# Layer-0 edge-feature split: the two subtractions move from VectorE to GpSimd, with a deeper `rest` buffer and re-staggered gather, copy and metadata loops

A Trainium2 kernel in raw Bass, reviewed for correctness before it was run.

## The reference

~~~python
import numpy as np
import jax
import jax.numpy as jnp
def _softmax(x, axis=-1):
    return jax.nn.softmax(x, axis=axis)
def _gelu(x):
    return jax.nn.gelu(x, approximate=True)
def _silu(x):
    return jax.nn.silu(x)
def _sigmoid(x):
    return jax.nn.sigmoid(x)
def _layernorm(x, axis=-1, eps=1e-05):
    m = jnp.mean(x, axis=axis, keepdims=True)
    v = jnp.var(x, axis=axis, keepdims=True)
    return (x - m) / jnp.sqrt(v + eps)
def _scatter_add(tgt, idx, src, axis=0):
    return tgt.at[idx].add(src)
def _segment_sum(src, seg, n):
    return jax.ops.segment_sum(src, seg, n)
kernel_name = 'mk_gnn_resnorm_d2_gnn_r16_c14c93'
def setup_inputs(seed: int=0):
    np.random.seed(seed)
    _w = jnp.asarray
    def _rec_inputs():
        import jax
        import jax.numpy as jnp
        _gk = jax.random.key(seed)
        x = -0.0009044 + 1 * jax.random.normal(jax.random.fold_in(_gk, 1), (6250, 16), jnp.float32)
        src = jax.random.randint(jax.random.fold_in(_gk, 2), (200000,), 0, 6250, jnp.int32)
        dst = jnp.minimum((6250 * jax.random.uniform(jax.random.fold_in(_gk, 3), (200000,)) ** 2.0).astype(jnp.int32), 99999)
        _o = jnp.argsort(dst, stable=True)
        src = src[_o]
        dst = dst[_o]
        edge_attr_16 = -3.57403e-05 + 0.999761 * jax.random.normal(jax.random.fold_in(_gk, 12), (200000, 16), jnp.float32)
        edge_attr_8 = -5.3897e-05 + 0.999841 * jax.random.normal(jax.random.fold_in(_gk, 13), (200000, 8), jnp.float32)
        node_vec1 = -0.00472126 + 0.997171 * jax.random.normal(jax.random.fold_in(_gk, 15), (6250, 1), jnp.float32)
        return (x, src, dst, edge_attr_16, edge_attr_8, node_vec1)
    x, src, dst, edge_attr_16, edge_attr_8, node_vec1 = _rec_inputs()
    def _L0_gnn_setup():
        import jax, jax.numpy as jnp
        import numpy as np
        N_NODES = 6250
        N_EDGES = 200000
        D_NODE = 16
        D_EDGE = 8
        D_HIDDEN = 16
        key = jax.random.key(seed)
        ks = jax.random.split(key, 8)
        node_features = jax.random.normal(ks[0], (N_NODES, D_NODE), dtype=jnp.float32)
        edge_attr_e3nn = jax.random.normal(ks[1], (N_EDGES, D_EDGE), dtype=jnp.float32)
        node_attr_scalar_raw = jax.random.normal(ks[2], (N_NODES, 1), dtype=jnp.float32)
        W_msg_tp = jax.random.normal(ks[3], (D_NODE, D_EDGE, D_HIDDEN), dtype=jnp.float32)
        W_msg_lin = jax.random.normal(ks[4], (D_HIDDEN, D_HIDDEN), dtype=jnp.float32)
        W_upd_tp = jax.random.normal(ks[5], (D_NODE, D_HIDDEN, D_HIDDEN), dtype=jnp.float32)
        W_upd_lin = jax.random.normal(ks[6], (D_HIDDEN, D_NODE), dtype=jnp.float32)
        edge_index = jax.random.randint(ks[7], (2, N_EDGES), 0, N_NODES, dtype=jnp.int64)
        return {'node_features': node_features, 'edge_attr_e3nn': edge_attr_e3nn, 'node_attr_scalar_raw': node_attr_scalar_raw, 'W_msg_tp': W_msg_tp, 'W_msg_lin': W_msg_lin, 'W_upd_tp': W_upd_tp, 'W_upd_lin': W_upd_lin, 'edge_index': edge_index}
    _L0_gnn_all = _L0_gnn_setup()
    _L0_gnn_in = {k: v for k, v in _L0_gnn_all.items() if k in ('W_msg_tp', 'W_msg_lin', 'W_upd_tp', 'W_upd_lin')}
    del _L0_gnn_all
    def _L1_gnn_setup():
        import jax, jax.numpy as jnp
        import numpy as np
        N_NODES = 1875
        N_EDGES = 18750
        IN_FEATS = 16
        OUT_FEATS = 16
        EDGE_DIM = 16
        key = jax.random.key(seed)
        ks = jax.random.split(key, 8)
        feat = jax.random.normal(ks[0], (N_NODES, IN_FEATS), dtype=jnp.float32)
        efeat = jax.random.normal(ks[1], (N_EDGES, EDGE_DIM), dtype=jnp.float32)
        W_msg = jax.random.normal(ks[2], (EDGE_DIM, IN_FEATS * OUT_FEATS), dtype=jnp.float32) * 0.1
        b_msg = jnp.zeros((IN_FEATS * OUT_FEATS,), dtype=jnp.float32)
        W_attn = jax.random.normal(ks[3], (EDGE_DIM, IN_FEATS * OUT_FEATS), dtype=jnp.float32) * 0.1
        b_attn = jnp.zeros((IN_FEATS * OUT_FEATS,), dtype=jnp.float32)
        src = jax.random.randint(ks[4], (N_EDGES,), 0, N_NODES, dtype=jnp.int32)
        dst = jax.random.randint(ks[5], (N_EDGES,), 0, N_NODES, dtype=jnp.int32)
        return {'feat': feat, 'efeat': efeat, 'W_msg': W_msg, 'b_msg': b_msg, 'W_attn': W_attn, 'b_attn': b_attn, 'src': src, 'dst': dst}
    _L1_gnn_all = _L1_gnn_setup()
    _L1_gnn_in = {k: v for k, v in _L1_gnn_all.items() if k in ('W_msg', 'b_msg', 'W_attn', 'b_attn')}
    del _L1_gnn_all
    return {'x': x, 'src': src, 'dst': dst, 'edge_attr_16': edge_attr_16, 'edge_attr_8': edge_attr_8, 'node_vec1': node_vec1, 'L0_gnn_W_msg_tp': _L0_gnn_in['W_msg_tp'], 'L0_gnn_W_msg_lin': _L0_gnn_in['W_msg_lin'], 'L0_gnn_W_upd_tp': _L0_gnn_in['W_upd_tp'], 'L0_gnn_W_upd_lin': _L0_gnn_in['W_upd_lin'], 'L1_gnn_W_msg': _L1_gnn_in['W_msg'], 'L1_gnn_b_msg': _L1_gnn_in['b_msg'], 'L1_gnn_W_attn': _L1_gnn_in['W_attn'], 'L1_gnn_b_attn': _L1_gnn_in['b_attn']}
def reference(x, src, dst, edge_attr_16, edge_attr_8, node_vec1, L0_gnn_W_msg_tp, L0_gnn_W_msg_lin, L0_gnn_W_upd_tp, L0_gnn_W_upd_lin, L1_gnn_W_msg, L1_gnn_b_msg, L1_gnn_W_attn, L1_gnn_b_attn):
    import jax
    import jax.numpy as jnp
    def _L0_gnn_ref(node_features, edge_attr_e3nn, node_attr_scalar_raw, W_msg_tp, W_msg_lin, W_upd_tp, W_upd_lin, edge_index):
        import jax, jax.numpy as jnp
        import numpy as np
        N_NODES = 6250
        N_EDGES = 200000
        D_NODE = 16
        D_EDGE = 8
        D_HIDDEN = 16
        n_nodes = node_features.shape[0]
        row = edge_index[0]
        col = edge_index[1]
        norm_msg_tp = 1.0 / np.float32(np.sqrt(D_NODE * D_EDGE))
        norm_upd_tp = 1.0 / np.float32(np.sqrt(D_NODE * D_HIDDEN))
        norm_lin = 1.0 / np.float32(np.sqrt(D_HIDDEN))
        x_j = node_features[col]
        m = jnp.einsum('ei,ej,ijh->eh', x_j, edge_attr_e3nn, W_msg_tp) * norm_msg_tp
        m = jax.nn.silu(m)
        m = m @ W_msg_lin * norm_lin
        agg = jax.ops.segment_sum(m, row, num_segments=n_nodes)
        u = jnp.einsum('ni,nh,ihk->nk', node_features, agg, W_upd_tp) * norm_upd_tp
        u = jax.nn.silu(u)
        u = u @ W_upd_lin * norm_lin
        return node_features + u
    def _L1_gnn_ref(feat, efeat, W_msg, b_msg, W_attn, b_attn, src, dst):
        import jax, jax.numpy as jnp
        import numpy as np
        N_NODES = 1875
        N_EDGES = 18750
        IN_FEATS = 16
        OUT_FEATS = 16
        EDGE_DIM = 16
        N, in_f = feat.shape
        E = efeat.shape[0]
        w_m = (efeat @ W_msg + b_msg).reshape(E, in_f, -1)
        w_a = (efeat @ W_attn + b_attn).reshape(E, in_f, -1)
        h_src = feat[src][:, :, None]
        e1 = w_m * h_src
        e2 = w_a * h_src
        seg_max = jax.ops.segment_max(e2, dst, num_segments=N)
        ex = jnp.exp(e2 - seg_max[dst])
        denom = jax.ops.segment_sum(ex, dst, num_segments=N)
        attn = ex / denom[dst]
        ft = jax.ops.segment_sum(e1 * attn, dst, num_segments=N)
        return ft.sum(axis=1)
    edge_index = jnp.stack([src, dst])
    x = _layernorm(x + _L0_gnn_ref(x, edge_attr_8, node_vec1, L0_gnn_W_msg_tp, L0_gnn_W_msg_lin, L0_gnn_W_upd_tp, L0_gnn_W_upd_lin, edge_index), axis=-1)
    x = _layernorm(x + _L1_gnn_ref(x, edge_attr_16, L1_gnn_W_msg, L1_gnn_b_msg, L1_gnn_W_attn, L1_gnn_b_attn, src, dst), axis=-1)
    return x
_drawn_inputs = setup_inputs
def setup_inputs(seed=0):
    import zlib
    import numpy as np
    out = dict(_drawn_inputs(seed))
    spreads = {'L1_gnn_b_msg': (0.0, 0.1), 'L1_gnn_b_attn': (0.0, 0.1)}
    factors = {}
    for name, (base, spread) in spreads.items():
        noise = np.random.default_rng([zlib.crc32(name.encode()), seed]).standard_normal(out[name].shape)
        drawn = base * np.exp(spread * noise) if base else spread * noise
        out[name] = jnp.asarray(drawn.astype(out[name].dtype))
    for name, factor in factors.items():
        out[name] = (out[name] * factor).astype(out[name].dtype)
    return out
~~~

## The kernel before

This version passed the check below.

Parts that the change does not touch are left out, as marked.

~~~python
from contextlib import ExitStack
import concourse.bass as bass
from concourse import mybir
F32 = mybir.dt.float32
F16 = mybir.dt.float16
BF16 = mybir.dt.bfloat16
I32 = mybir.dt.int32
ALU = mybir.AluOpType
ACT = mybir.ActivationFunctionType
AX = mybir.AxisListType.X
N = 6250
E = 200000
D = 16
DE = 8
P = 125
CH = E // P
J = 8
LANES = 128
B4 = 4
ROW8, ROW16 = 1000, 2000
WORDS = 3
LO = 8
HI = -(-N // LO)
NB = -(-HI // 128)
NG = NB * LO
NPAD = NB * 128 * LO
HIP = NB * 128
C = D * D
BIG = 1.0e38
SMP = 8
SBL = CH // SMP
PL = 128
TN = -(-N // PL)
RN = 10
NEAR = 5
GP = 128
G4 = 4
NTB = 5
NT = 214
GT = 2 * NT
U = 8
MW = 15
KS = 99
EW = 51
HI3, MID2, LOW1, ONE1 = 0, 3 * D, 5 * D, 6 * D
EMPTY, NEUTRAL = GP * GT, GP * GT + 1
ROWS = GP * GT + 2
SKIP = ROWS
assert GP * GT * G4 >= E + (G4 - 1) * N and J == 2 * G4
EPS = 1e-5
FULL = N // (128 * LO)
REST = (N - FULL * 128 * LO) // LO
LAST = N - FULL * 128 * LO - REST * LO
CUT = 512
SAMPLE_STEP = 9
SEARCHES = (TN + 1) // RN
assert SEARCHES * RN == TN + 1 and PL * TN >= N and CH % SMP == 0
BLOCK_STEP = SAMPLE_STEP + 2
TOTAL_STEP = BLOCK_STEP + TN + 1 + 7
PAY_STEP = TOTAL_STEP + 6
FILL_STEP = PAY_STEP + 5
OVER_STEP = FILL_STEP + 2
KEY_STEP = OVER_STEP + 1 + 4 + 4 + 1 + 2 + 2
GROUP_STEPS = KEY_STEP + 6
def gnn(nc, x, src, dst, ea16, ea8, node_vec1, Wmt, Wml, Wut, Wul, Wm, bm, Wa, ba, out):
    ctx = ExitStack()
    with ctx:
        def sb(name, shape, dt=F32):
            return ctx.enter_context(nc.sbuf_tensor(name, shape, dt))
        def sem(name):
            return ctx.enter_context(nc.semaphore(name))
        btab = nc.dram_tensor("btab", (NPAD, DE * D), F32, kind="Internal").ap()
        x1tab = nc.dram_tensor("x1tab", (NPAD, D), F32, kind="Internal").ap()
        smax = nc.dram_tensor("smax", (ROWS, C), F32, kind="Internal").ap()
        ssum = nc.dram_tensor("ssum", (ROWS, 2 * C), F32, kind="Internal").ap()
        lasttab = nc.dram_tensor("lasttab", (NPAD,), I32, kind="Internal").ap()
        stab = nc.dram_tensor("stab", (G4 + E + G4, WORDS), I32, kind="Internal").ap()
        tab8 = nc.dram_tensor("tab8", (G4 + E + G4, DE), F32, kind="Internal").ap()
        tab16 = nc.dram_tensor("tab16", (G4 + E + G4, D), F32, kind="Internal").ap()
        etab = nc.dram_tensor("etab", (GP, NT, J * EW), I32, kind="Internal").ap()
        meta1 = nc.dram_tensor("meta1", (GP, NT, MW), I32, kind="Internal").ap()
        gtab = nc.dram_tensor("gtab", (GP * GT, 4), F32, kind="Internal").ap()
# ... lines 83 to 128 left out
        def gsb(name, shape, dt=F32):
            return groups.enter_context(nc.sbuf_tensor(name, shape, dt))
# ... lines 131 to 147 left out
        pg = groups.enter_context(nc.psum_tensor("pg", [128, 2, CUT], F32))
# ... lines 149 to 156 left out
        with ExitStack() as st:
            def tsb(name, shape, dt=F32):
                return st.enter_context(nc.sbuf_tensor(name, shape, dt))
# ... lines 160 to 198 left out
            pt = st.enter_context(nc.psum_tensor("pt", [128, 2, CUT], F32))
            pb = st.enter_context(nc.psum_tensor("pb", [128, 2, 2, CUT], F32))
            block = st.enter_context(nc.Block())
            @block.sync
            def _(sp):
                sp.dma_start(smpi[:, :], dst.rearrange("(p a e) -> p a e", p=P, a=SMP)[:, :, 0], allow_slow_non_contiguous=True).then_inc(sample_in, 16)
                sp.dma_start(srci[:, :], src.rearrange("(p e) -> p e", p=P)).then_inc(index_in, 16)
                sp.wait_ge(consts_made, 12)
# ... lines 207 to 291 left out
            def _(v):
# ... lines 293 to 302 left out
                note(v.tensor_reduce(lanes_at[:, :], not_over[:, :, :], AX, ALU.add))
                note(v.tensor_tensor(lane_of[:, :, :], not_over[:, :, 0:PL], not_over[:, :, 1:PL + 1], ALU.subtract))
                v.wait_ge(g_step, count[0])
                link(v, v.scalar_tensor_tensor(out=within[:, :], in0=lanes_at[:, :], scalar=-float(TN), in1=smp[:, :],
                                               op0=ALU.mult, op1=ALU.add))
                link(v, v.tensor_tensor(under[:, :, :], bound[:, PL + 1:].unsqueeze(1).to_broadcast([P, SMP, TN + 1]),
                                        within[:, :].unsqueeze(2).to_broadcast([P, SMP, TN + 1]), ALU.is_gt))
                assert count[0] == SAMPLE_STEP
                v.wait_ge(consts_made, 4)
# ... lines 312 to 338 left out
                deg, num, run, has, final, lastg = (ngf[:, i, :] for i in range(6))
                link(v, v.tensor_tensor(deg, first[:, 1:], first[:, 0:TN], ALU.subtract))
                link(v, v.tensor_scalar(deg, deg, float(G4 - 1), None, ALU.add))
                link(v, v.tensor_copy(ngi[:, :], deg))
# ... lines 343 to 347 left out
                v.tensor_scalar(has, num, 0.0, None, ALU.is_gt)
                link(v, v.tensor_tensor(deg, run, num, ALU.subtract))
                v.wait_ge(g_pe, 2)
                link(v, v.tensor_copy(base[0:PL, 0:1], pg[0:PL, 1, 0:1]))
# ... lines 352 to 375 left out
                v.wait_ge(w_step, 1)
                v.tensor_tensor(w1r[:, :], w1f, w1p[:, 0, :], ALU.subtract).then_inc(w_step, 1)
                v.wait_ge(w_step, 2)
                v.tensor_copy(w1p[:, 1, :], w1r[:, :]).then_inc(w_step, 1)
                v.wait_ge(w_step, 3)
                v.tensor_tensor(w1r[:, :], w1r[:, :], w1p[:, 1, :], ALU.subtract).then_inc(w_step, 1)
                v.wait_ge(w_step, 4)
                v.tensor_copy(w1p[:, 2, :], w1r[:, :]).then_inc(w_step, 1)
            @block.tensor
            def _(pe):
# ... lines 386 to 400 left out
                for s in range(NG // 4):
# ... lines 402 to 404 left out
                    for r in range(4):
                        ins = pe.matmul(pb[:, (s // 2) % 2, s % 2, r * 128:(r + 1) * 128], xt[:, 4 * s + r, :], w0t[:, :],
                                        start=True, stop=True)
                    ins.then_inc(b_made, 1)
                pe.wait_ge(g_step, TOTAL_STEP)
                pe.matmul(pg[:, 1, 0:1], tri[0:PL, :], ngf[:, 2, TN - 1:TN], start=True, stop=True).then_inc(g_pe, 1)
            @block.scalar
            def _(act):
# ... lines 413 to 428 left out
                              ea8.rearrange("(q e) c -> q (e c)", e=ROW8 // DE)).then_inc(tables_in, 16)
                act.dma_start(tab16[G4:G4 + E, :].rearrange("(q e) c -> q (e c)", e=ROW16 // D),
                              ea16.rearrange("(q e) c -> q (e c)", e=ROW16 // D)).then_inc(tables_in, 16)
        with ExitStack() as st:
            def tsb(name, shape, dt=F32):
                return st.enter_context(nc.sbuf_tensor(name, shape, dt))
            mt = tsb("mt", [LANES, B4, MW], I32)
            hl = tsb("hl", [LANES, B4, J, WORDS], I32)
            hi = tsb("hi", [LANES, B4, J])
            e8 = tsb("e8", [LANES, B4, J, DE])
            e16 = tsb("e16", [LANES, B4, J, D])
            joined = tsb("joined", [LANES, B4, J, EW], I32)
            rest = tsb("rest", [LANES, 2, J, D])
            bg = tsb("bg", [LANES, B4, 2, D * DE])
            z = tsb("z", [LANES, 2, J, D, DE])
            msg = tsb("msg", [LANES, 2, J, D])
            sact = tsb("sact", [LANES, 2, J, D])
            s1 = tsb("s1", [LANES, 2, J, D], BF16)
            s2 = tsb("s2", [LANES, 2, J, D], BF16)
            s3 = tsb("s3", [LANES, 2, J, D], BF16)
            res = tsb("res", [LANES, 2, J, D])
            ohl = tsb("ohl", [LANES, 2, J, LO], BF16)
            stt = tsb("stt", [LANES, 2, 3, J, LO, D], BF16)
            ohh = tsb("ohh", [LANES, 2, J, HI], BF16)
            zb = tsb("zb", [LANES, CUT], BF16)
            fixed = tsb("fixed", [1, 2, 3 * C])
            ohx = tsb("ohx", [LANES, 2, J, LO, D], BF16)
            pagg = st.enter_context(nc.psum_tensor("pagg", [128, 2, CUT], F32))
            words_in = [sem(f"l0_words_in{h}") for h in range(B4)]
# ... lines 458 to 461 left out
            ones_made = sem("l0_ones_made")
            high_split = sem("l0_high_split")
            rest_split = sem("l0_rest_split")
            mid_split = sem("l0_mid_split")
            low_split = sem("l0_low_split")
            join_out = [sem(f"l0_join_out{h}") for h in range(B4)]
            z_done = sem("l0_z_done")
            msg_done = sem("l0_msg_done")
            hi_done = sem("l0_hi_done")
            act_done = sem("l0_act_done")
            res_done = sem("l0_res_done")
# ... lines 473 to 484 left out
            G = J // G4
            WINDOW, MASKS0, NODES0 = 0, 4, 13
            def steps(eng, body):
                for n in range(B4):
                    body(n, n, 0)
                with eng.Fori(1, NT // B4) as t:
                    for c in range(B4):
                        body(B4 * t + c, c, t)
                for n in range(NT // B4 * B4, NT):
                    body(n, n % B4, n // B4)
            def split(h, lo, hi):
                return joined[:, h, :, 0:EW - 1].bitcast(BF16)[:, :, lo:hi]
            @block.sync
            def _(sp):
                def load(k, c):
                    sp.dma_start(mt[:, c, :], meta1.rearrange("p t c -> p (t c)")[:, bass.ds(k * MW, MW)]).then_inc(meta_in[c], 16)
                def load_after(k, c):
                    sp.wait_ge(rest_split, k + 1)
                    sp.nop(nofuse=True)
                    load(k + B4, c)
                def store(k, c):
                    sp.wait_ge(low_split, k + 1)
                    sp.nop(nofuse=True)
                    sp.dma_start(etab.rearrange("p t c -> p (t c)")[:, bass.ds(k * J * EW, J * EW)],
                                 joined[:, c, :, :].rearrange("p j c -> p (j c)")).then_inc(join_out[c], 16)
                sp.wait_ge(gtab_out, 16 * TN)
                sp.dma_start(gt[:, :, :].rearrange("p t c -> p (t c)"),
                             gtab.rearrange("(p t) c -> p (t c)", p=GP)).then_inc(gtab_in, 16)
                sp.wait_ge(rows_made, 4)
                for r in range(2):
# ... lines 515 to 522 left out
                for n in range(1, B4):
                    load_after(n, n)
                    store(n - 1, n - 1)
                with sp.Fori(1, NT // B4 - 1) as t:
                    for c in range(B4):
                        load_after(B4 * t + c, c)
                        store(B4 * t + c - 1, (c - 1) % B4)
                for n in range(NT // B4 * B4 - B4, NT):
                    if n + B4 < NT:
                        load_after(n, n % B4)
                    store(n - 1, (n - 1) % B4)
                store(NT - 1, (NT - 1) % B4)
                for c in range(B4):
                    sp.wait_ge(join_out[c], 16 + 16 * ((NT + 3 - c) // B4))
                sp.wait_ge(table_cleared, 64)
            @block.gpsimd
            def _(g):
                g.memset(fixed[:, :, :], 0.0).then_inc(rows_made, 1)
                g.wait_ge(rows_made, 1)
                g.memset(fixed[:, 0, C:3 * C].rearrange("p (i a o) -> p i a o", i=D, a=2)[:, :, 0, :], 1.0).then_inc(rows_made, 1)
                g.memset(fixed[:, 1, 0:C], -BIG).then_inc(rows_made, 1)
                g.memset(fixed[:, 0, 0:C], 0.0).then_inc(rows_made, 1)
                g.wait_ge(tables_in, 32)
                def gather(k, c, t):
                    at = lambda w: bass.IndirectOffsetOnAxis(ap=mt[:, c, w:w + 1], axis=0)
                    g.wait_ge(meta_in[c], 16 * (t + 1))
                    if not isinstance(t, int) or t > 0:
                        g.wait_ge(z_done, 2 * (k - B4 + 1))
                        g.nop(nofuse=True)
                    for h in range(G):
                        g.indirect_dma_start(bg[:, c, h, :], None, btab, at(NODES0 + h)).then_inc(gathered[c], 16)
                    g.indirect_dma_start(e8[:, c, :, :].rearrange("p j c -> p (j c)"), None, tab8, at(WINDOW)).then_inc(gathered[c], 16)
                    if not isinstance(t, int) or t > 0:
                        g.wait_ge(ohl_done, k - B4 + 1)
                        g.nop(nofuse=True)
                        g.wait_ge(src_kept, k - B4 + 1)
                        g.nop(nofuse=True)
                    g.indirect_dma_start(hl[:, c, :, :].rearrange("p j c -> p (j c)"), None, stab, at(WINDOW)).then_inc(words_in[c], 16)
                    if not isinstance(t, int) or t > 0:
                        g.wait_ge(rest_split, k - B4 + 1)
                        g.nop(nofuse=True)
                    g.indirect_dma_start(e16[:, c, :, :].rearrange("p j c -> p (j c)"), None, tab16, at(WINDOW)).then_inc(features_in[c], 16)
                steps(g, gather)
            @block.vector
            def _(v):
                v.memset(zb[:, :], 0.0).then_inc(zeroed, 1)
                for h in range(B4):
                    v.memset(split(h, ONE1, 2 * (EW - 1)), 1.0).then_inc(ones_made, 1)
                v.sem_inc(used, 2)
                def group_words():
                    v.wait_ge(gtab_in, 16)
                    for f in range(4):
                        note(v.tensor_tensor_scan(fill[:, f, :], gt[:, :, f], gt[:, :, f], -1.0, ALU.max, ALU.max))
                    v.wait_ge(g_step, count[0])
                    link(v, v.tensor_copy(prep[:, :], fill[:, :, GT - 1]))
# ... lines 578 to 590 left out
                    mask = lambda lo, n: m1[:, :, lo:lo + n].bitcast(F32)
                    link(v, v.tensor_tensor(aa, grp[:, :], gfirst, ALU.subtract))
                    link(v, v.scalar_tensor_tensor(out=aa, in0=aa, scalar=float(G4), in1=begin, op0=ALU.mult, op1=ALU.add))
                    by_pair = lambda t: t.rearrange("p (t g) -> p t g", g=2)
# ... lines 595 to 597 left out
                    link(v, v.tensor_scalar(by_pair(lowest)[:, :, 0], by_pair(lowest)[:, :, 1], -float(G4), None, ALU.add))
                    v.tensor_tensor(d1, aa, lowest, ALU.subtract)
                    link(v, v.tensor_tensor(d2, end, lowest, ALU.subtract))
                    slot = iota_lo[:, 0:G4].unsqueeze(1).to_broadcast([GP, GT, G4])
                    v.tensor_tensor(va[:, :, :], slot, d1.unsqueeze(2).to_broadcast([GP, GT, G4]), ALU.is_ge)
                    link(v, v.tensor_tensor(vb[:, :, :], slot, d2.unsqueeze(2).to_broadcast([GP, GT, G4]), ALU.is_lt))
                    link(v, v.tensor_tensor(va[:, :, :], va[:, :, :], vb[:, :, :], ALU.mult))
                    v.tensor_scalar(mask(4, J), va[:, :, :].rearrange("p (t g) j -> p t (g j)", g=2), 3 * BIG, -3 * BIG, ALU.mult, ALU.add)
# ... lines 606 to 615 left out
                    assert count[0] == KEY_STEP
                    v.tensor_tensor(ends[:, 6:7], ends[:, 0:1], ends[:, 1:2], ALU.is_equal)
                    link(v, v.tensor_reduce(ends[:, 3:4], d1, AX, ALU.add))
                    link(v, v.tensor_scalar(ends[:, 3:4], ends[:, 3:4], iota_p[:, 0:1], -1.0, ALU.add, ALU.add))
                    v.tensor_scalar(ends[:, 5:6], ends[:, 3:4], -1.0, float(NEUTRAL), ALU.mult, ALU.add)
                    link(v, v.tensor_scalar(iota_p[:, 1:2], iota_p[:, 0:1], float(GT - 1), None, ALU.add))
                    link(v, v.scalar_tensor_tensor(out=ends[:, 5:6], in0=ends[:, 5:6], scalar=ends[:, 6:7], in1=ends[:, 3:4],
                                                op0=ALU.mult, op1=ALU.add))
                    link(v, v.tensor_copy(hrow[:, :], ends[:, 5:6]))
                    v.wait_ge(g_pe, 5)
                    link(v, v.tensor_scalar(ends[:, 2:3], pg[:, 0, 0:1], -1.0, None, ALU.add))
                    assert count[0] == GROUP_STEPS, count[0]
                def rest_of(k, c):
                    v.wait_ge(high_split, k + 1)
                    v.tensor_tensor(rest[:, c % 2, :, :], e16[:, c, :, :], split(c, HI3, HI3 + D), ALU.subtract).then_inc(rest_split, 1)
                def lowest_of(k, c):
                    v.wait_ge(mid_split, k + 1)
                    v.tensor_tensor(split(c, LOW1, LOW1 + D), rest[:, c % 2, :, :], split(c, MID2, MID2 + D), ALU.subtract).then_inc(low_split, 1)
                def messages(k, c, t):
                    h = c % 2
                    v.wait_ge(gathered[c], 16 * (G + 1) * (t + 1))
                    for g in range(G):
                        these = slice(g * G4, (g + 1) * G4)
                        v.tensor_tensor(z[:, h, these, :, :],
                                        bg[:, c, g, :].rearrange("p (h j) -> p h j", h=D).unsqueeze(1).to_broadcast([LANES, G4, D, DE]),
                                        e8[:, c, these, :].unsqueeze(2).to_broadcast([LANES, G4, D, DE]), ALU.mult).then_inc(z_done, 1)
                    v.wait_ge(words_in[c], 16 * (t + 1))
                    v.wait_ge(meta_in[c], 16 * (t + 1))
                    hilo = hl[:, c, :, :].bitcast(F32)
                    v.tensor_tensor(hi[:, c, :], hilo[:, :, 0], mt[:, c, MASKS0:MASKS0 + J].bitcast(F32), ALU.add).then_inc(hi_done, 1)
                    v.wait_ge(z_done, 2 * k + 2)
                    v.tensor_reduce(msg[:, h, :, :], z[:, h, :, :, :], AX, ALU.add).then_inc(msg_done, 1)
                    v.tensor_tensor(ohl[:, h, :, :], iota_lo[0:LANES, :].unsqueeze(1).to_broadcast([LANES, J, LO]),
                                    hilo[:, :, 1].unsqueeze(2).to_broadcast([LANES, J, LO]), ALU.is_equal).then_inc(ohl_done, 1)
                def stationaries(k, c):
                    h = c % 2
                    v.wait_ge(used, k + 1)
                    v.wait_ge(act_done, 2 * k + 2)
                    v.tensor_tensor(res[:, h, :, :], sact[:, h, :, :], s1[:, h, :, :], ALU.subtract).then_inc(res_done, 1)
                    rest_of(k, c)
                    v.wait_ge(hi_done, k + 1)
                    for i in range(J):
                        v.tensor_scalar(ohh[:, h, i, :], iota_hi[0:LANES, :], hi[:, c, i:i + 1], None,
                                        ALU.is_equal).then_inc(ohh_done, 1)
                        if i == 0:
                            v.wait_ge(res_done, k + 1)
                            v.tensor_copy(s2[:, h, :, :], res[:, h, :, :]).then_inc(s2_done, 1)
                        if i == 2:
                            v.wait_ge(s2_done, k + 1)
                            v.tensor_tensor(s3[:, h, :, :], res[:, h, :, :], s2[:, h, :, :], ALU.subtract).then_inc(s3_done, 1)
                            lowest_of(k, c)
                        if i == 1:
                            v.wait_ge(ohx_done, k + 1)
                        if i in (3, 4, 5):
                            part = (s1, s2, s3)[i - 3]
                            if i == 5:
                                v.wait_ge(s3_done, k + 1)
                            v.tensor_tensor(stt[:, h, i - 3, :, :, :],
                                            part[:, h, :, :].unsqueeze(2).to_broadcast([LANES, J, LO, D]),
                                            ohx[:, h, :, :, :],
                                            ALU.mult).then_inc(stt_done, 1)
                group_words()
                messages(0, 0, 0)
                with v.Fori(0, NT // B4) as t:
                    for c in range(B4):
                        messages(B4 * t + c + 1, (c + 1) % B4, t + (c + 1) // B4)
                        stationaries(B4 * t + c, c)
                for k in range(NT // B4 * B4, NT):
                    if k + 1 < NT:
                        messages(k + 1, (k + 1) % B4, (k + 1) // B4)
                    stationaries(k, k % B4)
                v.memset(aggt[:, HI:HIP], 0.0)
                v.wait_ge(summed, 1)
                v.tensor_copy(aggt[:, 0:CUT], pagg[:, 0, :]).then_inc(agg_copied, 1)
                v.tensor_copy(aggt[:, CUT:HI], pagg[:, 1, 0:HI - CUT]).then_inc(agg_copied, 1)
            @block.scalar
            def _(act):
                for h in range(B4):
                    act.sem_inc(join_out[h], 16)
                act.wait_ge(ones_made, B4)
                def middle(k, c):
                    act.wait_ge(rest_split, k + 1)
                    act.copy(split(c, MID2, LOW1).rearrange("p j (a c) -> p j a c", a=2),
                             rest[:, c % 2, :, :].unsqueeze(2).to_broadcast([LANES, J, 2, D])).then_inc(mid_split, 1)
                def one_tile(k, c, t):
                    h = c % 2
                    act.wait_ge(join_out[c], 16 * (t + 1))
                    act.wait_ge(words_in[c], 16 * (t + 1))
                    act.copy(joined[:, c, :, EW - 1], hl[:, c, :, 2]).then_inc(src_kept, 1)
                    act.wait_ge(features_in[c], 16 * (t + 1))
                    act.copy(split(c, HI3, MID2).rearrange("p j (a c) -> p j a c", a=3),
                             e16[:, c, :, :].unsqueeze(2).to_broadcast([LANES, J, 3, D])).then_inc(high_split, 1)
                    act.wait_ge(ohl_done, k + 1)
                    act.copy(ohx[:, h, :, :, :], ohl[:, h, :, :].unsqueeze(3).to_broadcast([LANES, J, LO, D])).then_inc(ohx_done, 1)
                    act.wait_ge(msg_done, k + 1)
                    act.activation(sact[:, h, :, :], msg[:, h, :, :], ACT.Silu, scale=float((D * DE) ** -0.5)).then_inc(act_done, 1)
                    act.activation(s1[:, h, :, :], msg[:, h, :, :], ACT.Silu, scale=float((D * DE) ** -0.5)).then_inc(act_done, 1)
                    middle(k, c)
                with act.Fori(0, NT // B4) as t:
                    for c in range(B4):
                        one_tile(B4 * t + c, c, t)
                for n in range(NT // B4 * B4, NT):
                    one_tile(n, n % B4, n // B4)
            @block.tensor
            def _(pe):
                pe.wait_ge(zeroed, 1)
                pe.matmul(pagg[:, 0, :], zb[:, 0:128], zb[:, :], start=True, stop=False, skip_group_check=True)
                pe.matmul(pagg[:, 1, 0:HI - CUT], zb[:, 0:128], zb[:, 0:HI - CUT], start=True, stop=False, skip_group_check=True)
                pe.wait_ge(g_step, FILL_STEP)
                pe.transpose(pg[0:4, 0, 0:128], prep[:, :], ident[:, :]).then_inc(g_pe, 1)
                pe.wait_ge(g_step, OVER_STEP)
                pe.transpose(pg[:, 1, 0:4], pre[:, 1, :], ident[0:4, 0:4]).then_inc(g_pe, 1)
                pe.wait_ge(g_step, KEY_STEP)
                pe.matmul(pg[:, 0, 0:1], shift[:, :], ends[:, 4:5], start=True, stop=True).then_inc(g_pe, 1)
                def one_tile(k, c, t):
                    h = c % 2
                    pe.wait_ge(stt_done, 3 * k + 3)
                    pe.wait_ge(ohh_done, J * k + J)
                    for i in range(J):
                        for a in range(3):
                            w = stt[:, h, a, i, :, :].rearrange("p l c -> p (l c)")
                            pe.matmul(pagg[:, 0, :], w, ohh[:, h, i, 0:CUT], start=False, stop=False, skip_group_check=True)
                            ins = pe.matmul(pagg[:, 1, 0:HI - CUT], w, ohh[:, h, i, CUT:HI], start=False, stop=False,
                                            skip_group_check=True)
                    ins.then_inc(used, 1)
                steps(pe, one_tile)
                pe.matmul(pagg[:, 0, :], zb[:, 0:128], zb[:, :], start=False, stop=True, skip_group_check=True)
                pe.matmul(pagg[:, 1, 0:HI - CUT], zb[:, 0:128], zb[:, 0:HI - CUT], start=False, stop=True,
                          skip_group_check=True).then_inc(summed, 1)
        groups.close()
        def layer_norm(v, step, base):
# ... lines 747 to 750 left out
            v.wait_ge(step, base + 2)
            v.tensor_tensor(a(yc), a(y), stat[:, 1, :].unsqueeze(2).to_broadcast([128, NG, D]), ALU.subtract).then_inc(step, 1)
            v.wait_ge(step, base + 3)
            v.tensor_tensor(a(y), a(yc), a(yc), ALU.mult).then_inc(step, 1)
# ... lines 755 to 759 left out
        def layer_norm_end(v, step, base, root):
# ... lines 761 to 763 left out
            v.wait_ge(step, base + 1)
            v.tensor_tensor(a(y), a(yc), stat[:, 0, :].unsqueeze(2).to_broadcast([128, NG, D]), ALU.mult).then_inc(step, 1)
            return base + 2
        with ExitStack() as st:
            def tsb(name, shape, dt=F32):
                return st.enter_context(nc.sbuf_tensor(name, shape, dt))
# ... lines 770 to 774 left out
            pa = st.enter_context(nc.psum_tensor("pa", [128, 2, CUT], F32))
            pc = st.enter_context(nc.psum_tensor("pc", [128, 2, CUT], F32))
            pu = st.enter_context(nc.psum_tensor("pu", [128, 2, CUT], F32))
            pv = st.enter_context(nc.psum_tensor("pv", [128, 2, CUT], F32))
# ... lines 779 to 793 left out
            def _(pe):
                for b in range(NB):
                    ins = pe.matmul(bank(pa, b), aggt[:, b * 128:(b + 1) * 128], wlin[:, :], start=True, stop=True)
                ins.then_inc(agg_made, 1)
                for s in range(NG // 2):
                    if s >= 2:
                        pe.wait_ge(prod_done, s - 1)
                    for r in range(2):
                        ins = pe.matmul(pc[:, s % 2, r * C:(r + 1) * C], xt[:, 2 * s + r, :], wu[0:D, :], start=True, stop=True)
                    ins.then_inc(c_made, 1)
                pe.wait_ge(us_done, 1)
# ... lines 805 to 808 left out
                for b in range(NB):
                    ins = pe.matmul(bank(pv, b), ut[:, b, :], wul[:, :], start=True, stop=True)
                ins.then_inc(v_made, 1)
            @block.vector
            def _(v):
# ... lines 814 to 821 left out
                for s in range(NG // 2):
# ... lines 823 to 825 left out
                    v.tensor_tensor(prod[:, s % 2, :, :, :], pc[:, s % 2, :].rearrange("p (r h k) -> p r h k", r=2, h=D),
                                    ag[:, 2 * s:2 * s + 2, :].unsqueeze(3).to_broadcast([128, 2, D, D]),
                                    ALU.mult).then_inc(prod_done, 1)
                    v.wait_ge(prod_done, s + 1)
# ... lines 830 to 853 left out
        with ExitStack() as st:
            def tsb(name, shape, dt=F32):
                return st.enter_context(nc.sbuf_tensor(name, shape, dt))
# ... lines 857 to 865 left out
            pt = st.enter_context(nc.psum_tensor("pt1", [128, J, 128], BF16))
            gap = st.enter_context(nc.psum_tensor("gap", [128, C], F32))
            pw = st.enter_context(nc.psum_tensor("pw", [128, 4, CUT], F32))
            ps = st.enter_context(nc.psum_tensor("ps", [128, 2, CUT], F32))
# ... lines 870 to 893 left out
            H = J // 2
            MS = 5
            FIRST_NEG, SECOND_NEG, KEEP, MASKS, FORGET = 1, 2, 3, 4, 12
# ... lines 897 to 917 left out
            def _(sp):
# ... lines 919 to 943 left out
                for q in range(4):
                    sp.wait_ge(stored[q], 32 * ((NT + 3 - q) // 4))
            @block.gpsimd
            def _(g):
                g.memset(state[:, 3, :], 0.0).then_inc(primed, 1)
                g.wait_ge(primed, 1)
                def body(t, q):
                    if at := tile(t, q, 3):
                        n, b, r = at
                        g.wait_ge(tile_in[b], 32 * (r + 1))
                        wait(g, w_used, 2 + H * (n - 3) if not isinstance(n, int) or n >= 4 else 0)
                        wait(g, fourth_used, n - 3)
                        g.nop(nofuse=True)
# ... lines 957 to 1016 left out
            def _(pe):
# ... lines 1018 to 1021 left out
                def body(t, q):
                    def weigh(at, i):
# ... lines 1024 to 1028 left out
                        pe.matmul(pw[:, i % 4, :], et[:, b % 2, i, :], w99[:, :],
                                  start=True, stop=True).then_inc(w_made, 1)
                    def total(at, i):
                        n, b, r = at
# ... lines 1033 to 1059 left out
                    if now:
                        n, b, r = now
                        pe.wait_ge(chain, MS * n + 5)
                        pe.matmul(gap[:, :], nident[:, :], state[:, b % 4, 0:C], start=False, stop=True).then_inc(gap_done, 1)
                    if done:
                        n, b, r = done
# ... lines 1066 to 1081 left out
            def _(v):
# ... lines 1083 to 1123 left out
                def less_most(at, half):
# ... lines 1125 to 1127 left out
                    v.tensor_tensor(s, s, channels(state[:, b % 4, half * C:(half + 1) * C]).unsqueeze(1).to_broadcast([GP, H, D, D]),
                                    ALU.subtract).then_inc(less, 1)
                def products(at, half):
                    n, b, r = at
# ... lines 1132 to 1170 left out
        with ExitStack() as st:
            def tsb(name, shape, dt=F32):
                return st.enter_context(nc.sbuf_tensor(name, shape, dt))
# ... lines 1174 to 1196 left out
            pm = st.enter_context(nc.psum_tensor("pm", [128, 5, 4, 128], F32))
# ... lines 1198 to 1204 left out
            LAST_STEP = 22
# ... lines 1206 to 1219 left out
            FS = 7
# ... lines 1221 to 1286 left out
            def _(v):
                def sums_of_heads_and_tails():
# ... lines 1289 to 1301 left out
                    for s in range(2):
                        v.tensor_copy(both[:, s, :].rearrange("p (i a o) -> p i a o", i=D, a=2),
                                      ht[:, s, 0:C].rearrange("p (i o) -> p i o", i=D).unsqueeze(2).to_broadcast([GP, D, 2, D])).then_inc(m_beside, 1)
                    v.wait_ge(turned, 1)
                    n = 0
# ... lines 1307 to 1325 left out
                    v.tensor_tensor(wgt[:, :, :], cs[:, 0, :, :, :].rearrange("c f p s -> c f (p s)"), top[:, :, :],
                                    ALU.subtract).then_inc(step, 1)
                    v.wait_ge(step, 20)
                    v.tensor_tensor(dec[:, :, 1:], dec[:, :, 1:], top[:, :, 1:], ALU.subtract).then_inc(step, 1)
                def seq(a, f):
                    return cs[:, a, f, :, :].rearrange("c p s -> c (p s)")
# ... lines 1332 to 1344 left out
                def merged_features():
# ... lines 1346 to 1356 left out
                    v.wait_ge(m_step, 4)
                    v.tensor_tensor(ym[:, :, :], xm[:, :, :], mft[:, :, :], ALU.subtract).then_inc(m_step, 1)
                    v.wait_ge(m_step, 5)
                    v.tensor_reduce(mstat[:, 0, :], ym[:, :, :], AX, ALU.add).then_inc(m_step, 1)
                    v.wait_ge(m_step, 6)
                    v.tensor_scalar(mstat[:, 1, :], mstat[:, 0, :], 1.0 / D, None, ALU.mult).then_inc(m_step, 1)
                    v.wait_ge(m_step, 7)
                    v.tensor_tensor(ymc[:, :, :], ym[:, :, :], mstat[:, 1, :].unsqueeze(2).to_broadcast([GP, 2, D]), ALU.subtract).then_inc(m_step, 1)
                    v.wait_ge(m_step, 8)
                    v.tensor_tensor(ym[:, :, :], ymc[:, :, :], ymc[:, :, :], ALU.mult).then_inc(m_step, 1)
# ... lines 1367 to 1370 left out
                def merged_end():
                    v.wait_ge(m_root, 1)
                    v.reciprocal(mstat[:, 0, :], mstat[:, 2, :]).then_inc(n_step, 1)
                    v.wait_ge(n_step, 1)
                    v.tensor_tensor(ym[:, :, :], ymc[:, :, :], mstat[:, 0, :].unsqueeze(2).to_broadcast([GP, 2, D]), ALU.mult).then_inc(m_step, 1)
                def features(b):
                    s, t = tab[:, b % NTB, :, 0, :], tab[:, b % NTB, :, 1, :]
# ... lines 1378 to 1407 left out
                v.wait_ge(f_step, FS * NB)
                v.tensor_tensor(y[:, :, :, :], y[:, :, :, :], ft[:, :, :, :], ALU.subtract).then_inc(n_step, 1)
                v.wait_ge(n_step, 2)
                base = layer_norm(v, n_step, 2)
# ... lines 1412 to 1439 left out
_INS = ['x', 'src', 'dst', 'edge_attr_16', 'edge_attr_8', 'node_vec1', 'L0_gnn_W_msg_tp', 'L0_gnn_W_msg_lin',
        'L0_gnn_W_upd_tp', 'L0_gnn_W_upd_lin', 'L1_gnn_W_msg', 'L1_gnn_b_msg', 'L1_gnn_W_attn', 'L1_gnn_b_attn']
_OUTS = [((N, D), 'float32')]
def kernel(**inputs):
# ... lines 1444 to 1449 left out
    for name in _INS:
        a = _np.ascontiguousarray(inputs[name])
        arrays[f"in_{name}_dram"] = a
        args.append(nc.dram_tensor(f"in_{name}_dram", a.shape, _mybir.dt.from_np(a.dtype), kind="ExternalInput").ap())
    for i, (shape, dtype) in enumerate(_OUTS):
        dt = _mybir.dt.from_np(_np.dtype(dtype))
        args.append(nc.dram_tensor(f"out_{i}_dram", shape, dt, kind="ExternalOutput").ap())
# ... lines 1457 to 1460 left out
~~~

## The change

The change takes the two subtractions that split edge features into three bf16 parts, `rest_of` and `lowest_of`, off the busy VectorE and runs them on GpSimd between gathers. GpSimd handles tile k-4's first remainder and tile k-5's last part while it prepares tile k. `rest` grows to `B4` slots, and ScalarE writes the middle part one tile late so that it rarely waits. Metadata reloads are now released by `hi_done` and `high_split` instead of `rest_split`.

~~~diff
--- before.py
+++ after.py
@@ -437,9 +437,9 @@
             hi = tsb("hi", [LANES, B4, J])
             e8 = tsb("e8", [LANES, B4, J, DE])
             e16 = tsb("e16", [LANES, B4, J, D])
             joined = tsb("joined", [LANES, B4, J, EW], I32)
-            rest = tsb("rest", [LANES, 2, J, D])
+            rest = tsb("rest", [LANES, B4, J, D])
             bg = tsb("bg", [LANES, B4, 2, D * DE])
             z = tsb("z", [LANES, 2, J, D, DE])
             msg = tsb("msg", [LANES, 2, J, D])
             sact = tsb("sact", [LANES, 2, J, D])
@@ -498,9 +498,11 @@
             def _(sp):
                 def load(k, c):
                     sp.dma_start(mt[:, c, :], meta1.rearrange("p t c -> p (t c)")[:, bass.ds(k * MW, MW)]).then_inc(meta_in[c], 16)
                 def load_after(k, c):
-                    sp.wait_ge(rest_split, k + 1)
+                    sp.wait_ge(hi_done, k + 1)
+                    sp.nop(nofuse=True)
+                    sp.wait_ge(high_split, k + 1)
                     sp.nop(nofuse=True)
                     load(k + B4, c)
                 def store(k, c):
                     sp.wait_ge(low_split, k + 1)
@@ -542,8 +544,16 @@
                 g.memset(fixed[:, 0, C:3 * C].rearrange("p (i a o) -> p i a o", i=D, a=2)[:, :, 0, :], 1.0).then_inc(rows_made, 1)
                 g.memset(fixed[:, 1, 0:C], -BIG).then_inc(rows_made, 1)
                 g.memset(fixed[:, 0, 0:C], 0.0).then_inc(rows_made, 1)
                 g.wait_ge(tables_in, 32)
+                def rest_of(k, c):
+                    g.wait_ge(high_split, k + 1)
+                    g.nop(nofuse=True)
+                    g.tensor_tensor(rest[:, c, :, :], e16[:, c, :, :], split(c, HI3, HI3 + D), ALU.subtract).then_inc(rest_split, 1)
+                def lowest_of(k, c):
+                    g.wait_ge(mid_split, k + 1)
+                    g.nop(nofuse=True)
+                    g.tensor_tensor(split(c, LOW1, LOW1 + D), rest[:, c, :, :], split(c, MID2, MID2 + D), ALU.subtract).then_inc(low_split, 1)
                 def gather(k, c, t):
                     at = lambda w: bass.IndirectOffsetOnAxis(ap=mt[:, c, w:w + 1], axis=0)
                     g.wait_ge(meta_in[c], 16 * (t + 1))
                     if not isinstance(t, int) or t > 0:
@@ -558,12 +568,25 @@
                         g.wait_ge(src_kept, k - B4 + 1)
                         g.nop(nofuse=True)
                     g.indirect_dma_start(hl[:, c, :, :].rearrange("p j c -> p (j c)"), None, stab, at(WINDOW)).then_inc(words_in[c], 16)
                     if not isinstance(t, int) or t > 0:
+                        if not isinstance(k, int) or k > B4:
+                            lowest_of(k - B4 - 1, (c + B4 - 1) % B4)
+                        rest_of(k - B4, c)
                         g.wait_ge(rest_split, k - B4 + 1)
                         g.nop(nofuse=True)
                     g.indirect_dma_start(e16[:, c, :, :].rearrange("p j c -> p (j c)"), None, tab16, at(WINDOW)).then_inc(features_in[c], 16)
-                steps(g, gather)
+                for n in range(2 * B4):
+                    gather(n, n % B4, n // B4)
+                with g.Fori(2, NT // B4) as t:
+                    for c in range(B4):
+                        gather(B4 * t + c, c, t)
+                for n in range(NT // B4 * B4, NT):
+                    gather(n, n % B4, n // B4)
+                for n in range(NT - B4, NT):
+                    lowest_of(n - 1, (n - 1) % B4)
+                    rest_of(n, n % B4)
+                lowest_of(NT - 1, (NT - 1) % B4)
             @block.vector
             def _(v):
                 v.memset(zb[:, :], 0.0).then_inc(zeroed, 1)
                 for h in range(B4):
@@ -624,14 +647,8 @@
                     link(v, v.tensor_copy(hrow[:, :], ends[:, 5:6]))
                     v.wait_ge(g_pe, 5)
                     link(v, v.tensor_scalar(ends[:, 2:3], pg[:, 0, 0:1], -1.0, None, ALU.add))
                     assert count[0] == GROUP_STEPS, count[0]
-                def rest_of(k, c):
-                    v.wait_ge(high_split, k + 1)
-                    v.tensor_tensor(rest[:, c % 2, :, :], e16[:, c, :, :], split(c, HI3, HI3 + D), ALU.subtract).then_inc(rest_split, 1)
-                def lowest_of(k, c):
-                    v.wait_ge(mid_split, k + 1)
-                    v.tensor_tensor(split(c, LOW1, LOW1 + D), rest[:, c % 2, :, :], split(c, MID2, MID2 + D), ALU.subtract).then_inc(low_split, 1)
                 def messages(k, c, t):
                     h = c % 2
                     v.wait_ge(gathered[c], 16 * (G + 1) * (t + 1))
                     for g in range(G):
@@ -651,9 +668,8 @@
                     h = c % 2
                     v.wait_ge(used, k + 1)
                     v.wait_ge(act_done, 2 * k + 2)
                     v.tensor_tensor(res[:, h, :, :], sact[:, h, :, :], s1[:, h, :, :], ALU.subtract).then_inc(res_done, 1)
-                    rest_of(k, c)
                     v.wait_ge(hi_done, k + 1)
                     for i in range(J):
                         v.tensor_scalar(ohh[:, h, i, :], iota_hi[0:LANES, :], hi[:, c, i:i + 1], None,
                                         ALU.is_equal).then_inc(ohh_done, 1)
@@ -662,9 +678,8 @@
                             v.tensor_copy(s2[:, h, :, :], res[:, h, :, :]).then_inc(s2_done, 1)
                         if i == 2:
                             v.wait_ge(s2_done, k + 1)
                             v.tensor_tensor(s3[:, h, :, :], res[:, h, :, :], s2[:, h, :, :], ALU.subtract).then_inc(s3_done, 1)
-                            lowest_of(k, c)
                         if i == 1:
                             v.wait_ge(ohx_done, k + 1)
                         if i in (3, 4, 5):
                             part = (s1, s2, s3)[i - 3]
@@ -695,9 +710,9 @@
                 act.wait_ge(ones_made, B4)
                 def middle(k, c):
                     act.wait_ge(rest_split, k + 1)
                     act.copy(split(c, MID2, LOW1).rearrange("p j (a c) -> p j a c", a=2),
-                             rest[:, c % 2, :, :].unsqueeze(2).to_broadcast([LANES, J, 2, D])).then_inc(mid_split, 1)
+                             rest[:, c, :, :].unsqueeze(2).to_broadcast([LANES, J, 2, D])).then_inc(mid_split, 1)
                 def one_tile(k, c, t):
                     h = c % 2
                     act.wait_ge(join_out[c], 16 * (t + 1))
                     act.wait_ge(words_in[c], 16 * (t + 1))
@@ -709,14 +724,18 @@
                     act.copy(ohx[:, h, :, :, :], ohl[:, h, :, :].unsqueeze(3).to_broadcast([LANES, J, LO, D])).then_inc(ohx_done, 1)
                     act.wait_ge(msg_done, k + 1)
                     act.activation(sact[:, h, :, :], msg[:, h, :, :], ACT.Silu, scale=float((D * DE) ** -0.5)).then_inc(act_done, 1)
                     act.activation(s1[:, h, :, :], msg[:, h, :, :], ACT.Silu, scale=float((D * DE) ** -0.5)).then_inc(act_done, 1)
-                    middle(k, c)
-                with act.Fori(0, NT // B4) as t:
+                    if not isinstance(k, int) or k > 0:
+                        middle(k - 1, (c + B4 - 1) % B4)
+                for n in range(B4):
+                    one_tile(n, n, 0)
+                with act.Fori(1, NT // B4) as t:
                     for c in range(B4):
                         one_tile(B4 * t + c, c, t)
                 for n in range(NT // B4 * B4, NT):
                     one_tile(n, n % B4, n // B4)
+                middle(NT - 1, (NT - 1) % B4)
             @block.tensor
             def _(pe):
                 pe.wait_ge(zeroed, 1)
                 pe.matmul(pagg[:, 0, :], zb[:, 0:128], zb[:, :], start=True, stop=False, skip_group_check=True)
~~~

## The check

The check is the build for the chip, then a run in the instruction-level simulator with its race detector on. The run must end, and the outputs must be finite and agree with the reference within bounds. The ways it can end:

A. it passes
B. a data race: two accesses to the same memory (SBUF, PSUM or DRAM) that nothing orders, a PSUM bank conflict among them
C. a semaphore race: a wait that different increments can meet, or an increment or clear that is not ordered with a wait and can change what the wait sees
D. deadlock or hang: instructions wait on each other for ever, whether the build finds the cycle, the simulator stops, or the run times out
E. NaN or inf turns up in an output or on the way
F. wrong values: finite, but they differ from the reference by more than the check allows
G. a read of memory that was never written or still holds another tile's data, or an access out of bounds
H. the build refuses the kernel: no space, an operand or instruction that the hardware rules do not allow, or a check of the builder such as low-precision accumulation
I. the chip stops the program with an error

## The review, before the run

NT = 214 and B4 = 4, so NT // B4 = 53 and tiles 212 and 213 are the tail.

**Trip counts.**
- On GpSimd, gathers 0..7 are unrolled, `g.Fori(2, 53)` covers 8..211, and then come 212 and 213.
- `rest_of(k - B4, c)` runs for k = 4..213, giving tiles 0..209. The epilogue adds 210..213, for 214 increments of `rest_split`.
- `lowest_of(k - B4 - 1, ...)` is skipped at k = 4 and runs for k = 5..213, giving 0..208. The epilogue adds 209..212, and the last call adds 213, for 214 increments of `low_split`.
- On ScalarE, `middle(k - 1, ...)` covers 0..212 and the trailing call covers 213.
- The slot `(c + B4 - 1) % B4` is (k-1) % 4 for `middle` and (k-5) % 4 for `lowest_of`. Both are right.

**Deadlock (the place that deserves the least trust).** GpSimd now blocks in order on ScalarE inside `gather`.
- `gather(n+4)` needs `load(n+4)`, which SP issues in `load_after(n)` before it blocks in `store(n-1)`. The `lowest_of(n-1)` that this store awaits sits in that same gather, so the order holds.
- That `lowest_of(n-1)` needs `middle(n-1)` at the end of `one_tile(n)`. This needs `rest_of(n-1)`, which is in the earlier `gather(n+3)`.
- `gather(n+3)` itself needs only `messages(n-1)` and ScalarE up to the end of `one_tile(n-1)`.
- `one_tile(n)` needs `store(n-4)`, so `lowest_of(n-4)` in `gather(n+1)`, which needs only `middle(n-4)` from `one_tile(n-3)`.
- VectorE's `messages(n+1)` needs `gather(n+1)`, whose waits reach back to `messages(n-3)`. No cycle appears.
- Start: `rest_of(0)` in gather 4 needs `high_split` 1 and feeds `middle(0)` in `one_tile(1)`. `lowest_of(0)` in gather 5 then releases `store(0)`.
- End: `rest_of(209)` in gather 213 feeds `middle(209)` in `one_tile(210)`, then `lowest_of(209)` in the epilogue. The chain closes at `middle(213)` and `lowest_of(213)`.

**`mt[:, c]` reuse, now released earlier.** Its readers are the four kinds of gather and the mask add.
- VectorE issues `hi` only after waiting on `gathered[c]` and `words_in[c]`, so `hi_done` k+1 covers the bg, e8 and hl gathers and the mask read.
- `high_split` k+1 follows ScalarE's `features_in[c]` wait, so it covers the e16 gather. SP waits for both.
- The waits on `meta_in[c]` are passed before the next load can add 16.

**`rest[c]`.**
- `rest_of(k)` to `middle(k)` is ordered by `rest_split`; `middle(k)` to `lowest_of(k)` by `mid_split`.
- Reuse by `rest_of(k+4)` is ordered by `low_split`, `store(k)`, `join_out[c]`, `one_tile(k+4)` and `high_split` k+5. It does not lean on GpSimd program order.

**`e16[c]`.** The next gather waits on `rest_split` k-B4+1, and `rest_of` waited on `high_split`, so both readers are finished.

**`joined[c]`.** `low_split` follows `mid_split`, which follows the source-word and high-part copies on ScalarE, so `store` reads a complete row. Later writes wait on `join_out[c]`. The column ranges 0–48, 48–80, 80–96 and 96–100 are disjoint.

**Waits removed from VectorE.**
- `msg` is protected by `act_done`, and `ohl` by `ohx_done`.
- ScalarE's reuse of `ohx`, `sact` and `s1` in tile k+2 waits on `ohl_done` or `msg_done` k+3. VectorE raises these after `stationaries(k)`, and those waits are unchanged.
- No ordering needed the old `high_split` or `mid_split` waits on VectorE.

**Semaphores.** `rest_split` and `low_split` are still raised by a single engine, now GpSimd. `hi_done` only gains a waiter, and `high_split` trades VectorE's wait for waits on SP and GpSimd. All thresholds are monotonic counts.

**Build and numerics.**
- The operands are SBUF, 128 partitions from 0, [128, 8, 16], with bf16 offsets aligned. GpSimd touches no PSUM.
- Mixed fp32/bf16 subtract is ordinary elementwise arithmetic, which the GPSIMD Engine Reference page of the Trainium skill says is computed in fp32. Values should match the VectorE version.
- `rest` costs 1 KiB more per partition, against roughly 78 KiB of tiles visible in this scope. The group buffers are partly left out, so space is a small residual risk.

Chances: A 0.89, B 0.04, C 0.01, D 0.03, E 0.00, F 0.01, G 0.00, H 0.02, I 0.00.

Forecast: A.

## The result

The version passed the check.

## An earlier try

An earlier version of this change read memory that it had not written, or went out of bounds:

~~~text
RuntimeError: Attempt to read data for sbuf tensor rest (id: 79) accessed memory that's potentially conflicting with
  - whole (line 159, 
~~~

From that version to this one:

~~~diff
--- before.py
+++ after.py
@@ -569,19 +569,25 @@
                         g.nop(nofuse=True)
                     g.indirect_dma_start(hl[:, c, :, :].rearrange("p j c -> p (j c)"), None, stab, at(WINDOW)).then_inc(words_in[c], 16)
                     if not isinstance(t, int) or t > 0:
                         if not isinstance(k, int) or k > B4:
                             lowest_of(k - B4 - 1, (c + B4 - 1) % B4)
                         rest_of(k - B4, c)
                         g.wait_ge(rest_split, k - B4 + 1)
                         g.nop(nofuse=True)
                     g.indirect_dma_start(e16[:, c, :, :].rearrange("p j c -> p (j c)"), None, tab16, at(WINDOW)).then_inc(features_in[c], 16)
-                steps(g, gather)
+                for n in range(2 * B4):
+                    gather(n, n % B4, n // B4)
+                with g.Fori(2, NT // B4) as t:
+                    for c in range(B4):
+                        gather(B4 * t + c, c, t)
+                for n in range(NT // B4 * B4, NT):
+                    gather(n, n % B4, n // B4)
                 for n in range(NT - B4, NT):
                     lowest_of(n - 1, (n - 1) % B4)
                     rest_of(n, n % B4)
                 lowest_of(NT - 1, (NT - 1) % B4)
             @block.vector
             def _(v):
                 v.memset(zb[:, :], 0.0).then_inc(zeroed, 1)
                 for h in range(B4):
                     v.memset(split(h, ONE1, 2 * (EW - 1)), 1.0).then_inc(ones_made, 1)
~~~

## Which parts matter

Each of these was run through the same check:

- the change without its part at lines 628 to 655 (from `def rest_of(k, c):`) of the kernel before: failed with a data race ("RaceCondition: Single-core race (core 0) / WRITE(rest) without proper synchronization with prior op WRITE(rest) which is DVE instruction #161, but this WRITE is only synchronized with DVE instructions through #154. / Prior Instruction I-1637 : DVE TensorTensor wait:S[l0_high_split]>=R[DVE_tmp_1620] out=[dt.float32@rest_set:[[512, 128], [1, 128]]] in=[dt.float32@e16_set:[[512, 128], [1, 128]], dt.bfloat16@joined_set:[[3264, 128], [102, 8], [1, 16]]] op=AluOpType.subtract  update:S[l0_rest_split]++1")

## Why

**Which iterations are Python integers.** The test `if not isinstance(k, int) or k > B4:` must skip exactly one case, k = 4, where `lowest_of(k - B4 - 1, ...)` would name tile -1. It can skip only while `k` is a Python integer.

The earlier try used `steps(g, gather)`. There tiles 0..3 are unrolled and `eng.Fori(1, NT // B4)` begins at t = 1, so tile 4 already has a loop value for `k`. The test was then true and `lowest_of(-1, 3)` was emitted. Its wait, `mid_split` ≥ 0, holds at once, so it read `rest[:, 3]` before any `rest_of` had written that slot. The run stopped with "Attempt to read data for sbuf tensor rest (id: 79)", the bytes named as potentially conflicting with `whole`.

This version unrolls `range(2 * B4)` and starts the loop at `g.Fori(2, NT // B4)`, so k = 4 is an integer and is skipped. Counted out, `low_split` gets tiles 0..208 in the gathers, 209..212 in the epilogue and 213 at the end, 214 in all. The extra call would also have put the `low_split` count one ahead of its thresholds, which that run did not reach.

**One engine owns the subtraction.** With the part at lines 628 to 655 left out, VectorE keeps `rest_of` and its call, while GpSimd has its own. The run failed with a data race on two writes of `rest`, the prior one a DVE TensorTensor that updates `l0_rest_split`. Thresholds such as `k + 1` on `rest_split` mean what they say only when the count rises once per tile, in tile order; a second engine raising it for the same tiles breaks that.

**Metadata release.** `rest_of(k)` now sits in `gather(k + 4)`, behind `g.wait_ge(meta_in[c], 16 * (t + 1))`. On SP, `load_after(k)` waits first and then issues `load(k + 4)`. Had it kept `sp.wait_ge(rest_split, k + 1)`, SP would wait for GpSimd's `rest_of(k)` and GpSimd for SP's load: a deadlock (not run). The new waits are enough. `hi_done` follows VectorE's waits on `gathered[c]` and `words_in[c]` and is raised by the mask add itself; `high_split` follows ScalarE's wait on `features_in[c]`. All readers of `mt[:, c]` are covered.

**The store one tile behind.** SP runs `load_after(n, ...)` and then `store(n - 1, ...)`. That store needs `lowest_of(n - 1)` in `gather(n + 4)`, whose metadata was already requested. Storing tile n there instead would need `gather(n + 5)`, whose load comes later on SP, and would hang (not run).

**`rest` and `e16`.** `rest_split` orders `rest_of(k)` before `middle(k)`, and `mid_split` orders `middle(k)` before `lowest_of(k)`. With four slots, `rest_of(k + 4)` is ordered behind both by `low_split`, `store(k)`, `join_out[c]` and `high_split`. The next `e16` gather waits on `rest_split`, which itself follows `high_split`.

**Not settled.** No run shows whether two `rest` slots would have been enough. The pass says nothing of speed.

## On a chip

The pass does not show that the move saves time: the GPSIMD Engine Reference page of the Trainium skill has GpSimd about twice as slow as VectorE on two-input elementwise work, and sharing SBUF interfaces with it. Nothing shown is a chip run, so how GpSimd rounds the bf16 output of `lowest_of` on silicon also rests on nothing shown.

## The review in hindsight

The forecast was right. The step that decided it was the deadlock trace: "`gather(n+4)` needs `load(n+4)`, which SP issues in `load_after(n)` before it blocks in `store(n-1)`", followed back through `middle` and `rest_of` and checked at both ends. The trip counts of 214 for `rest_split` and `low_split` closed the off-by-one question.

One real gap: the review states that `lowest_of` "is skipped at k = 4" and that gathers 0..7 are unrolled, but does not connect the two. The skip exists only because `k` is still a Python integer at 4, and the earlier try shows that the shared `steps` helper, with its loop from t = 1, breaks it. Likewise it found the new metadata release safe without saying that the old wait on `rest_split` could no longer stay.

## What to carry to other kernels

When a software-pipelined loop is staggered further, compute the smallest tile index that each delayed call receives on the first loop trip. A Python guard of the form `not isinstance(k, int) or k > B4` protects only the iterations in which `k` is a Python integer; a loop value that is not one passes it, and a `wait_ge` for a count of zero stops nothing.

When work moves to another engine, remove the old copy together with its semaphore increments. Two writers of one buffer were reported here as a race.
